# A change to a kernel

A Trainium2 kernel in Tile for eight cores. Each change is traced through the code before it is run; then its result is given, and at the end why.

## The inputs

From the reference program:

~~~python
kernel_name = 'mk_adj_ffn_d1_adj_r2_b35186'
~~~

The reference program's inputs, by name, type and shape, before any split over the cores:

~~~text
x: bfloat16 [10000, 128]
adj: bfloat16 [10000, 10000]
L0_gnn_item_feat: bfloat16 [10000, 128]
L0_gnn_W_item: bfloat16 [128, 128]
L0_gnn_b_item: bfloat16 [128]
L0_gnn_W_user: bfloat16 [128, 128]
L0_gnn_b_user: bfloat16 [128]
L0_ffn_Wg: bfloat16 [128, 8]
L0_ffn_bg: bfloat16 [8]
L0_ffn_bias: bfloat16 [8]
L0_ffn_W1: bfloat16 [8, 128, 256]
L0_ffn_b1: bfloat16 [8, 256]
L0_ffn_W2: bfloat16 [8, 256, 128]
L0_ffn_b2: bfloat16 [8, 128]
~~~

## The kernel

This version passes the check below.

~~~python
from contextlib import ExitStack
import concourse.tile as tile
from concourse import bass, mybir
from concourse.expressions import smax
from concourse.libnrt import CoreAddress, get_dma_mask_from_physical, logical_to_physical_core_id
BF = mybir.dt.bfloat16
F32 = mybir.dt.float32
U32 = mybir.dt.uint32
ACTF = mybir.ActivationFunctionType
ALU = mybir.AluOpType
POOL = mybir.EngineType.Pool
R = 1264
PRE = 112
QW = 2496
Q3 = 8720
N = 10000
EPS = 1e-5
GROUPS = [[0, 1], [2, 3], [4, 5], [6, 7], [8, 9]]
UNITS = [(0, 10), (10, 10), (20, 10), (30, 10)]
def input_shard_spec():
    return {}
def kernel(tc, ins, outs):
    import numpy as np
    nc = tc.nc
    adj, x, F = ins["adj"], ins["x"], ins["L0_gnn_item_feat"]
    out = outs[0]
    pid = nc.sync.partition_id()
    rowN = nc.sync.snap(pid * R, min_val=0, max_val=7 * R)
    rowP = nc.sync.snap(smax(pid * R - PRE, 0), min_val=0, max_val=7 * R - PRE)
    with ExitStack() as es:
        cpool = es.enter_context(tc.sbuf_pool(name="const", bufs=1))
        apool = es.enter_context(tc.sbuf_pool(name="adjp", bufs=6))
        tpool = es.enter_context(tc.sbuf_pool(name="tp", bufs=6))
        wpool = es.enter_context(tc.sbuf_pool(name="work", bufs=2))
        ps_g = es.enter_context(tc.psum_pool(name="psg", bufs=2))
        ps_h = es.enter_context(tc.psum_pool(name="psh", bufs=2))
        ps_y = es.enter_context(tc.psum_pool(name="psy", bufs=2))
        ps_m = es.enter_context(tc.psum_pool(name="psm", bufs=2))
        es.enter_context(tc.manual_schedule())
        def C(shape, dt, name):
            return cpool.tile(shape, dt, name=name)
        id_d = nc.inline_tensor(np.eye(128, dtype=mybir.dt.np(BF)), name="ident_d")
        io_d = nc.inline_tensor(np.tile(np.arange(8, dtype=np.float32), (128, 1)), name="iota_d")
        ident = C([128, 128], BF, "ident")
        iota = C([128, 8], F32, "iota")
        xt = C([128, 10, 128], BF, "xt")
        w2 = C([128, 2, 128], BF, "w2")
        ft = C([128, 40, 260], BF, "ft")
        bi = C([128, 128], BF, "bi")
        bu = C([1, 128], BF, "bu")
        ones = C([1, 128], BF, "ones")
        zer = C([128, 130], BF, "zer")
        brow = C([8, 256], BF, "brow")
        b2 = C([8, 128], BF, "b2")
        wg = C([128, 8], BF, "wg")
        gb2 = C([128, 2, 8], BF, "gb2")
        gb = C([128, 8], F32, "gb")
        W1 = C([128, 8, 256], BF, "W1")
        W2 = C([128, 8, 256], BF, "W2")
        at9 = [C([128, 4, 1280], BF, f"at9{c}") for c in range(2)]
        mhalf = C([128, 10], F32, "mhalf")
        nc.gpsimd.memset(mhalf[:], -0.5)
        nc.vector.memset(ft[:, :, 0:2], 1.0)
        nc.vector.memset(ft[:, :, 258:260], 1.0)
        nc.vector.memset(ones[:], 1.0)
        nc.vector.memset(zer[:], 0.0)
        for c in range(2):
            nc.gpsimd.memset(at9[c][:, 3, :].bitcast(U32), 0)
        recv = [C([128, 7, len(g) * 128], BF, f"recv{i}") for i, g in enumerate(GROUPS)]
        def urows(t):
            if t < 8:
                return (rowN + (t // 2) * 256 + t % 2, 2, 128)
            return (rowN + 1024, 1, 128) if t == 8 else (rowP, 1, PRE)
        nc.scalar.dma_start(out=ident[:], in_=id_d[:, :])
        nc.scalar.dma_start(out=w2[:, 0, :], in_=ins["L0_gnn_W_item"][:, :])
        nc.scalar.dma_start(out=w2[:, 1, :], in_=ins["L0_gnn_W_user"][:, :])
        def load_f(q):
            b0, nb = UNITS[q]
            for a in range(4):
                n = 9 if (q == 3 and a < 3) else nb
                c0 = a * QW + b0 * 64 if (a < 3 or b0 < 20) else Q3 + (b0 - 20) * 64
                nc.sync.dma_start(out=ft[32 * a:32 * a + 32, b0:b0 + n, 2:258],
                                    in_=F[c0:c0 + n * 64, :].rearrange("(b i t) d -> i b (t d)", i=32, t=2))
            if b0 == 20:
                nc.gpsimd.memset(ft[96:120, 20, :], 0.0)
        chunks = {}
        def load_chunk(t, c):
            at = apool.tile([128, 4, 1280], BF, name="at") if t < 9 else at9[c]
            r0, step, cnt = urows(t)
            for a in range(4):
                n = 1216 if (c == 1 and a < 3) else 1280
                c0 = a * QW + c * 1280 if (a < 3 or c == 0) else Q3
                if t < 9:
                    src = adj[bass.ds(r0, 128, step=step) if step > 1 else bass.ds(r0, 128), c0:c0 + n]
                    nc.sync.dma_start(out=at[32 * a:32 * a + 32, :, 0:n], in_=src.rearrange("(n u) j -> u n j", u=32))
                else:
                    src = adj[bass.ds(r0, 96), c0:c0 + n]
                    nc.sync.dma_start(out=at[32 * a:32 * a + 32, 0:3, 0:n], in_=src.rearrange("(n u) j -> u n j", u=32))
                    nc.sync.dma_start(out=at[32 * a:32 * a + 16, 3, 0:n], in_=adj[bass.ds(r0 + 96, 16), c0:c0 + n])
            chunks[t, c] = at
        load_f(0)
        for k in range(4):
            nc.sync.dma_start(out=xt[:, 2 * k:2 * k + 2, :], in_=x[bass.ds(rowN + 256 * k, 256), :].rearrange("(p j) d -> p j d", j=2))
        load_chunk(0, 0)
        load_f(1)
        nc.sync.dma_start(out=xt[:, 8, :], in_=x[bass.ds(rowN + 1024, 128), :])
        nc.vector.memset(xt[96:128, 9, :], 0.0)
        nc.sync.dma_start(out=xt[0:PRE, 9, :], in_=x[bass.ds(rowP, PRE), :])
        load_chunk(0, 1)
        load_f(2)
        load_f(3)
        nc.gpsimd.dma_start(out=bi[:], in_=ins["L0_gnn_b_item"][None, :].broadcast_to([128, 128]))
        nc.gpsimd.dma_start(out=bu[:], in_=ins["L0_gnn_b_user"][None, :])
        nc.gpsimd.dma_start(out=wg[:], in_=ins["L0_ffn_Wg"][:, :])
        nc.gpsimd.dma_start(out=gb2[:, 0, :], in_=ins["L0_ffn_bg"][None, :].broadcast_to([128, 8]))
        nc.gpsimd.dma_start(out=gb2[:, 1, :], in_=ins["L0_ffn_bias"][None, :].broadcast_to([128, 8]))
        nc.gpsimd.dma_start(out=iota[:], in_=io_d[:, :])
        nc.gpsimd.dma_start(out=brow[:], in_=ins["L0_ffn_b1"][:, :])
        nc.gpsimd.dma_start(out=b2[:], in_=ins["L0_ffn_b2"][:, :])
        WT = C([128, 2, 128], BF, "WT")
        p = ps_m.tile([128, 2, 128], BF, name="m_ps")
        for i in range(2):
            nc.tensor.transpose(p[:, i, :], w2[:, i, :], ident[:])
        nc.scalar.copy(out=WT[:], in_=p[:])
        b1T = C([128, 2, 8], F32, "b1T")
        xnT = C([128, 10, 128], BF, "xnT")
        def norm_stats(src, js, tag):
            nt = len(js)
            st = wpool.tile([128, nt, 6], F32, name=f"st{tag}")
            mv = wpool.tile([128, nt, 2], F32, name=f"mv{tag}")
            for i, j in enumerate(js):
                nc.vector.bn_stats(out=st[:, i, :], in_=src(j))
            for i in range(nt):
                nc.vector.bn_aggr(out=mv[:, i, :], in_=st[:, i, :])
            rs = wpool.tile([128, nt, 2], F32, name=f"rs{tag}")
            nc.gpsimd.tensor_scalar(out=mv[:, :, 1:2], in0=mv[:, :, 1:2], scalar1=EPS, scalar2=None, op0=ALU.add)
            nc.gpsimd.tensor_tensor(out=rs[:, :, 0:1], in0=mv[:, :, 1:2], in1=mhalf[:, 0:nt].unsqueeze(2), op=ALU.pow)
            nc.vector.scalar_tensor_tensor(out=rs[:, :, 1:2], in0=mv[:, :, 0:1], scalar=-1.0, in1=rs[:, :, 0:1], op0=ALU.mult, op1=ALU.mult)
            return rs
        def normalise(src, js, rs, tag):
            xn = wpool.tile([128, len(js), 128], BF, name=f"xn{tag}")
            for i, j in enumerate(js):
                nc.scalar.activation(out=xn[:, i, :], in_=src(j), func=ACTF.Identity, bias=rs[:, i, 1:2], scale=rs[:, i, 0:1])
            return xn
        def transpose_tiles(xn, n, dst):
            p = ps_m.tile([128, n, 128], BF, name="m_ps")
            for q in range(n):
                nc.tensor.transpose(p[:, q, :], xn[:, q, :], ident[:])
            nc.scalar.copy(out=dst, in_=p[:])
        def ln1_stages():
            st = []
            for js in ([0, 1, 2, 3], [4, 5, 6, 7], [8, 9]):
                d = {}
                def a(js=js, d=d):
                    d["rs"] = norm_stats(lambda j: xt[:, j, :], js, "a")
                    d["xn"] = normalise(lambda j: xt[:, j, :], js, d["rs"], "a")
                def b(js=js, d=d):
                    transpose_tiles(d["xn"], len(js), xnT[:, js[0]:js[-1] + 1, :])
                st += [a, b]
            def c():
                p = ps_m.tile([128, 2, 8], BF, name="m_ps")
                for k in range(2):
                    nc.tensor.transpose(p[:, k, :], brow[:, k:256:2], ident[0:8, 0:8])
                nc.scalar.copy(out=b1T[:], in_=p[:])
                nc.vector.tensor_add(out=gb[:], in0=gb2[:, 0, :], in1=gb2[:, 1, :])
            return st + [c]
        cc = es.enter_context(tc.collective(replica_groups=[list(range(8))], shared_outs=[r[:] for r in recv], sems=5))
        Ts = {}
        def transposes(t, q):
            at = chunks[t, q // 2]
            T = tpool.tile([128, 10, 4, 64], BF, name="T")
            s = (q % 2) * 640
            nb = 9 if q == 3 else 10
            nc.vector.transpose(T[:, 0:nb].rearrange("p b n u -> p n b u").bitcast(U32),
                                at[:, :, s:s + nb * 64].rearrange("p n (b u) -> p n b u", u=64).bitcast(U32))
            if q == 3:
                nc.vector.transpose(T[96:128, 9].bitcast(U32), at[96:128, :, 1216:1280].bitcast(U32))
            Ts[t, q] = T
        Gs = {}
        def matmuls(t, q):
            T = Ts[t, q]
            if q == 0:
                Gs[t] = ps_g.tile([128, 130], F32, name="G")
                nc.tensor.matmul(Gs[t][:], lhsT=zer[:, 0:128], rhs=zer[:], start=True, stop=False)
            G = Gs[t]
            for b in range(10):
                p0 = 96 if (q == 3 and b == 9) else 0
                v = T[p0:128, b].rearrange("p n (u t) -> p (n u) t", t=2)
                last = q == 3 and b == 9
                nc.tensor.matmul(G[:, 0:129], lhsT=v[:, :, 0], rhs=ft[p0:128, 10 * q + b, 1:130], start=False, stop=False)
                nc.tensor.matmul(G[:, 1:130], lhsT=v[:, :, 1], rhs=ft[p0:128, 10 * q + b, 130:259], start=False, stop=last)
        gsum = {}
        def drain(t):
            gt = wpool.tile([128, 128], BF, name=f"gt{t % 2}")
            nc.scalar.copy(out=gt[:], in_=Gs[t][:, 1:129])
            s = wpool.tile([128, 1], F32, name=f"s{t % 2}")
            nc.vector.reduce_sum(out=s[:], in_=Gs[t][:, 0:130:129], axis=mybir.AxisListType.X)
            gsum[t] = (gt, s)
        sent = {}
        def store(g, home, tgt):
            total = sum(bin(get_dma_mask_from_physical(logical_to_physical_core_id(home[0] + q, home[1]), tgt)).count("1") for q in range(1, 8))
            cc.wait_inc(cc.sems[g], total, acquire=[recv[g][:]])
            if g < 4:
                store_rows(R + 256 * g, 7, 256, recv[g][:])
            else:
                v = recv[g][:].rearrange("p s (j d) -> p s j d", j=2)
                store_rows(R + 1024, 7, 128, v[:, :, 0, :])
                store_rows(R - PRE, 7, 128, v[0:PRE, :, 1, :])
        def store_rows(r0, n, w, src):
            base = out[r0:N, :]
            dst = bass.AP(base.tensor, base.offset, [[w, src.shape[0]], [R * 128, n], [1, w]])
            nc.gpsimd.dma_start(out=dst, in_=src)
        def exchange(g, o):
            sent[g] = o
            for arm in tc.SwitchCoreId([POOL], n=128):
                r = arm.logical % 8
                home = arm.logical - r
                tgt = logical_to_physical_core_id(home, arm.node_id_4)
                if r:
                    peer = CoreAddress.from_physical(tgt)
                    mask = get_dma_mask_from_physical(arm.pa.phys, tgt)
                    cc.remote_dma(recv[g][:, r - 1, :], o[:].rearrange("p j d -> p (j d)"), remote_sem=cc.sems[g],
                                  pid=peer.pnc, routing_id=peer.rid, dma_engine_mask=mask)
                else:
                    if g == 0:
                        cc.wait_entry_barrier(synchronizes=[recv[0][:]])
                    if g < 4:
                        nc.gpsimd.dma_start(out=out[256 * g:256 * g + 256, :].rearrange("(p j) d -> p j d", j=2), in_=o[:])
                    else:
                        nc.gpsimd.dma_start(out=out[1024:1152, :], in_=o[:, 0, :])
                    for q in ([g - 1] if 0 < g < 4 else [3, 4] if g == 4 else []):
                        store(q, (home, arm.node_id_4), tgt)
        def post_stages(g, final):
            js = GROUPS[g]
            nt = len(js)
            U = nt * 128
            d = {}
            W = wpool.tile
            def p1():
                p = ps_m.tile([128, nt, 128], BF, name="m_ps")
                for i, t in enumerate(js):
                    nc.tensor.transpose(p[:, i, :], gsum[t][0][:], ident[:])
                d["gT"] = W([128, nt, 128], BF, name="gT")
                nc.scalar.copy(out=d["gT"][:], in_=p[:])
            def p2():
                p = ps_m.tile([128, nt, 128], F32, name="m_ps")
                z = W([128, nt, 128], F32, name="z")
                d["x1"] = W([128, nt, 128], F32, name="x1")
                for i, t in enumerate(js):
                    nc.tensor.matmul(p[:, i, :], lhsT=xnT[:, t, :], rhs=WT[:, 1, :], start=True, stop=False)
                    nc.tensor.matmul(p[:, i, :], lhsT=ones[:], rhs=bu[:], start=False, stop=False)
                    nc.tensor.matmul(p[:, i, :], lhsT=d["gT"][:, i, :], rhs=WT[:, 0, :], start=False, stop=True)
                for i, t in enumerate(js):
                    nc.vector.scalar_tensor_tensor(out=z[:, i, :], in0=bi[:], scalar=gsum[t][1][:, 0:1], in1=p[:, i, :], op0=ALU.mult, op1=ALU.add)
                nc.vector.scalar_tensor_tensor(out=d["x1"][:], in0=z[:], scalar=0.0, in1=xt[:, js[0]:js[-1] + 1, :], op0=ALU.max, op1=ALU.add)
            def p3():
                src = lambda i: d["x1"][:, i, :]
                rs = norm_stats(src, list(range(nt)), "b")
                d["xn2"] = normalise(src, list(range(nt)), rs, "b")
            def p4():
                d["xT2"] = W([128, nt, 128], BF, name="xT2")
                transpose_tiles(d["xn2"], nt, d["xT2"][:])
            def p5():
                p = ps_m.tile([128, nt, 8], F32, name="m_ps")
                for i in range(nt):
                    nc.tensor.matmul(p[:, i, :], lhsT=d["xT2"][:, i, :], rhs=wg[:], start=True, stop=True)
                L = W([128, nt, 8], F32, name="L")
                nc.vector.tensor_tensor(out=L[:], in0=p[:], in1=gb[:].unsqueeze(1).broadcast_to([128, nt, 8]), op=ALU.add)
                M8 = d["M8"] = W([128, nt, 8], F32, name="M8")
                I8 = d["I8"] = W([128, nt, 8], U32, name="I8")
                for i in range(nt):
                    nc.vector.max(out=M8[:, i, :], in_=L[:, i, :])
                    nc.vector.max_index(out=I8[:, i, :], in_max=M8[:, i, :], in_values=L[:, i, :])
            def p6():
                M8, I8 = d["M8"], d["I8"]
                ev = nc.vector if final else nc.gpsimd
                ws = W([128, nt, 4], F32, name="ws")
                ev.tensor_sub(out=ws[:, :, 0:1], in0=M8[:, :, 1:2], in1=M8[:, :, 0:1])
                nc.scalar.activation(out=ws[:, :, 3:4], in_=ws[:, :, 0:1], func=ACTF.Sigmoid)
                nc.scalar.activation(out=ws[:, :, 2:3], in_=ws[:, :, 0:1], func=ACTF.Sigmoid, scale=-1.0)
                IF = W([128, nt, 2], F32, name="IF")
                nc.vector.tensor_copy(out=IF[:], in_=I8[:, :, 0:2])
                cb = W([128, 2, nt, 8], F32, name="cb")
                nc.vector.tensor_tensor(out=cb[:], in0=iota[:].unsqueeze(1).unsqueeze(1).broadcast_to([128, 2, nt, 8]),
                                        in1=IF[:].rearrange("p n q -> p q n").unsqueeze(3).broadcast_to([128, 2, nt, 8]), op=ALU.is_equal)
                ev.tensor_tensor(out=cb[:], in0=cb[:], in1=ws[:, :, 2:4].rearrange("p n q -> p q n").unsqueeze(3).broadcast_to([128, 2, nt, 8]), op=ALU.mult)
                c = d["c"] = W([128, nt, 8], F32, name="c")
                ev.tensor_add(out=c[:], in0=cb[:, 0], in1=cb[:, 1])
                d["cbf"] = W([128, nt, 8], BF, name="cbf")
                ev.tensor_copy(out=d["cbf"][:], in_=c[:])
            def p7():
                p = ps_m.tile([8, nt, 128], BF, name="m_ps")
                for i in range(nt):
                    nc.tensor.transpose(p[:, i, :], d["cbf"][:, i, :], ident[:])
                d["cT"] = W([8, nt, 128], BF, name="cT")
                nc.scalar.copy(out=d["cT"][:], in_=p[:])
            def p8():
                p = ps_m.tile([128, nt, 128], F32, name="m_ps")
                for i in range(nt):
                    nc.tensor.matmul(p[:, i, :], lhsT=d["cT"][:, i, :], rhs=b2[:], start=True, stop=True)
                nc.vector.tensor_tensor(out=d["x1"][:], in0=d["x1"][:], in1=p[:], op=ALU.add)
                if not final:
                    d["ys"] = W([128, 8, nt, 128], BF, name="ys")
                d["o"] = W([128, nt, 128], BF, name="o")
            def ex(e):
                def run():
                    if e < 8:
                        ph = ps_h.tile([128, 2, U], F32, name="ph")
                        h = W([128, 2, U], BF, name="h")
                        for k in range(2):
                            nc.tensor.matmul(ph[:, k, :], lhsT=W1[:, e, k:256:2], rhs=d["xT2"][:].rearrange("p j u -> p (j u)"), start=True, stop=True)
                        for k in range(2):
                            nc.scalar.activation(out=h[:, k, :], in_=ph[:, k, :], func=ACTF.Relu, bias=b1T[:, k, e:e + 1], scale=1.0)
                        d["h", e] = h
                    if e > 0:
                        f = e - 1
                        h = d["h", f]
                        py = ps_y.tile([128, nt, 128], F32, name="py")
                        for i in range(nt):
                            for k in range(2):
                                nc.tensor.matmul(py[:, i, :], lhsT=h[:, k, 128 * i:128 * i + 128], rhs=W2[:, f, 128 * k:128 * k + 128], start=(k == 0), stop=(k == 1))
                        for i in range(nt):
                            c = d["c"][:, i, f:f + 1]
                            if final:
                                nc.vector.scalar_tensor_tensor(out=(d["o"] if f == 7 else d["x1"])[:, i, :], in0=py[:, i, :], scalar=c,
                                                               in1=d["x1"][:, i, :], op0=ALU.mult, op1=ALU.add)
                            else:
                                nc.scalar.activation(out=d["ys"][:, f, i, :], in_=py[:, i, :], func=ACTF.Copy, scale=c)
                return run
            def fin():
                if not final:
                    ys = d["ys"]
                    for w in (4, 2, 1):
                        nc.gpsimd.tensor_add(out=ys[:, 0:w], in0=ys[:, 0:w], in1=ys[:, w:2 * w])
                    nc.gpsimd.tensor_add(out=d["o"][:], in0=d["x1"][:], in1=ys[:, 0])
            def send():
                exchange(g, d["o"])
            return [p1, p2, p3, p4, p5, p6, p7, p8] + [ex(e) for e in range(9)] + [fin, send]
        units = [(t, q) for g in GROUPS for t in g for q in range(4)]
        pending = ln1_stages()
        left = 4
        transposes(*units[0])
        transposes(*units[1])
        loads = [(t, c) for g in GROUPS for t in g for c in range(2)][2:]
        for u, (t, q) in enumerate(units):
            if u % 2 == 0 and loads:
                load_chunk(*loads.pop(0))
            if u == 4:
                nc.sync.dma_start(out=W1[:], in_=ins["L0_ffn_W1"][:, :, :].rearrange("e d h -> d e h"))
                nc.sync.dma_start(out=W2[:], in_=ins["L0_ffn_W2"][:, :, :].rearrange("e (p c) d -> p e (c d)", c=2))
            if u + 2 < len(units):
                transposes(*units[u + 2])
            matmuls(t, q)
            n = -(-len(pending) // left) if left > 0 else len(pending)
            for _ in range(n):
                pending.pop(0)()
            left -= 1
            if q == 3:
                drain(t)
                g = next(i for i, js in enumerate(GROUPS) if t in js)
                if t == GROUPS[g][-1]:
                    assert not pending
                    pending = post_stages(g, g == len(GROUPS) - 1)
                    left = 7
        for s in pending:
            s()
~~~

## The check

Each version is built for the chip and then run in the instruction-level simulator with its race detector on. The run must end, and the outputs must be finite and agree with the reference within bounds. A version can fail by a data race, a semaphore race, a deadlock, NaN or inf, wrong values, a read of memory that it has not written, or a refusal by the build. The simulator fills memory that was never written with NaN and refuses most reads of bytes that still belong to an earlier tile. Tile gives a tile its slot at its first write; tiles of one tag take their slots in the order in which the code first writes them, while other ready work may be reordered; a deadlock over slots is found when the kernel is built.

## Change 1, to the kernel above

~~~diff
--- before.py
+++ after.py
@@ -15,7 +15,7 @@
 Q3 = 8720
 N = 10000
 EPS = 1e-5
-GROUPS = [[0, 1], [2, 3], [4, 5], [6, 7], [8, 9]]
+GROUPS = [[0, 1], [2, 3], [4, 5], [6, 7], [8], [9]]
 UNITS = [(0, 10), (10, 10), (20, 10), (30, 10)]
 def input_shard_spec():
     return {}
@@ -27,6 +27,9 @@
     pid = nc.sync.partition_id()
     rowN = nc.sync.snap(pid * R, min_val=0, max_val=7 * R)
     rowP = nc.sync.snap(smax(pid * R - PRE, 0), min_val=0, max_val=7 * R - PRE)
+    pid_a = nc.scalar.partition_id()
+    rowA = nc.scalar.snap(pid_a * R, min_val=0, max_val=7 * R)
+    rowPA = nc.scalar.snap(smax(pid_a * R - PRE, 0), min_val=0, max_val=7 * R - PRE)
     with ExitStack() as es:
         cpool = es.enter_context(tc.sbuf_pool(name="const", bufs=1))
         apool = es.enter_context(tc.sbuf_pool(name="adjp", bufs=6))
@@ -64,13 +67,11 @@
         nc.vector.memset(ft[:, :, 258:260], 1.0)
         nc.vector.memset(ones[:], 1.0)
         nc.vector.memset(zer[:], 0.0)
-        for c in range(2):
-            nc.gpsimd.memset(at9[c][:, 3, :].bitcast(U32), 0)
         recv = [C([128, 7, len(g) * 128], BF, f"recv{i}") for i, g in enumerate(GROUPS)]
         def urows(t):
             if t < 8:
                 return (rowN + (t // 2) * 256 + t % 2, 2, 128)
-            return (rowN + 1024, 1, 128) if t == 8 else (rowP, 1, PRE)
+            return (rowN + 1024, 1, 128) if t == 8 else (rowP, 1, 128)
         nc.scalar.dma_start(out=ident[:], in_=id_d[:, :])
         nc.scalar.dma_start(out=w2[:, 0, :], in_=ins["L0_gnn_W_item"][:, :])
         nc.scalar.dma_start(out=w2[:, 1, :], in_=ins["L0_gnn_W_user"][:, :])
@@ -84,31 +85,36 @@
             if b0 == 20:
                 nc.gpsimd.memset(ft[96:120, 20, :], 0.0)
         chunks = {}
-        def load_chunk(t, c):
-            at = apool.tile([128, 4, 1280], BF, name="at") if t < 9 else at9[c]
+        def load_part(t, c, o, w):
+            if (t, c) not in chunks:
+                chunks[t, c] = apool.tile([128, 4, 1280], BF, name="at") if t < 9 else at9[c]
+            at = chunks[t, c]
             r0, step, cnt = urows(t)
             for a in range(4):
-                n = 1216 if (c == 1 and a < 3) else 1280
-                c0 = a * QW + c * 1280 if (a < 3 or c == 0) else Q3
-                if t < 9:
-                    src = adj[bass.ds(r0, 128, step=step) if step > 1 else bass.ds(r0, 128), c0:c0 + n]
-                    nc.sync.dma_start(out=at[32 * a:32 * a + 32, :, 0:n], in_=src.rearrange("(n u) j -> u n j", u=32))
-                else:
-                    src = adj[bass.ds(r0, 96), c0:c0 + n]
-                    nc.sync.dma_start(out=at[32 * a:32 * a + 32, 0:3, 0:n], in_=src.rearrange("(n u) j -> u n j", u=32))
-                    nc.sync.dma_start(out=at[32 * a:32 * a + 16, 3, 0:n], in_=adj[bass.ds(r0 + 96, 16), c0:c0 + n])
-            chunks[t, c] = at
+                n = min(w, (1216 if (c == 1 and a < 3) else 1280) - o)
+                c0 = o + (a * QW + c * 1280 if (a < 3 or c == 0) else Q3)
+                src = adj[bass.ds(r0, 128, step=step) if step > 1 else bass.ds(r0, 128), c0:c0 + n]
+                nc.sync.dma_start(out=at[32 * a:32 * a + 32, :, o:o + n], in_=src.rearrange("(n u) j -> u n j", u=32))
+        def load_chunk(t, c):
+            if t in (0, 9):
+                for o in (0, 640):
+                    load_part(t, c, o, 640)
+            else:
+                load_part(t, c, 0, 1280)
+        load_part(0, 0, 0, 640)
         load_f(0)
+        load_part(0, 0, 640, 640)
         for k in range(4):
-            nc.sync.dma_start(out=xt[:, 2 * k:2 * k + 2, :], in_=x[bass.ds(rowN + 256 * k, 256), :].rearrange("(p j) d -> p j d", j=2))
-        load_chunk(0, 0)
+            nc.scalar.dma_start(out=xt[:, 2 * k:2 * k + 2, :], in_=x[bass.ds(rowA + 256 * k, 256), :].rearrange("(p j) d -> p j d", j=2))
+        nc.scalar.dma_start(out=xt[:, 8, :], in_=x[bass.ds(rowA + 1024, 128), :])
+        nc.scalar.dma_start(out=xt[:, 9, :], in_=x[bass.ds(rowPA, 128), :])
         load_f(1)
-        nc.sync.dma_start(out=xt[:, 8, :], in_=x[bass.ds(rowN + 1024, 128), :])
-        nc.vector.memset(xt[96:128, 9, :], 0.0)
-        nc.sync.dma_start(out=xt[0:PRE, 9, :], in_=x[bass.ds(rowP, PRE), :])
-        load_chunk(0, 1)
+        load_part(0, 1, 0, 640)
         load_f(2)
+        load_part(0, 1, 640, 640)
         load_f(3)
+        load_chunk(1, 0)
+        load_chunk(1, 1)
         nc.gpsimd.dma_start(out=bi[:], in_=ins["L0_gnn_b_item"][None, :].broadcast_to([128, 128]))
         nc.gpsimd.dma_start(out=bu[:], in_=ins["L0_gnn_b_user"][None, :])
         nc.gpsimd.dma_start(out=wg[:], in_=ins["L0_ffn_Wg"][:, :])
@@ -135,7 +141,8 @@
             rs = wpool.tile([128, nt, 2], F32, name=f"rs{tag}")
             nc.gpsimd.tensor_scalar(out=mv[:, :, 1:2], in0=mv[:, :, 1:2], scalar1=EPS, scalar2=None, op0=ALU.add)
             nc.gpsimd.tensor_tensor(out=rs[:, :, 0:1], in0=mv[:, :, 1:2], in1=mhalf[:, 0:nt].unsqueeze(2), op=ALU.pow)
-            nc.vector.scalar_tensor_tensor(out=rs[:, :, 1:2], in0=mv[:, :, 0:1], scalar=-1.0, in1=rs[:, :, 0:1], op0=ALU.mult, op1=ALU.mult)
+            nc.gpsimd.tensor_scalar(out=mv[:, :, 0:1], in0=mv[:, :, 0:1], scalar1=-1.0, scalar2=None, op0=ALU.mult)
+            nc.gpsimd.tensor_tensor(out=rs[:, :, 1:2], in0=mv[:, :, 0:1], in1=rs[:, :, 0:1], op=ALU.mult)
             return rs
         def normalise(src, js, rs, tag):
             xn = wpool.tile([128, len(js), 128], BF, name=f"xn{tag}")
@@ -164,7 +171,7 @@
                 nc.scalar.copy(out=b1T[:], in_=p[:])
                 nc.vector.tensor_add(out=gb[:], in0=gb2[:, 0, :], in1=gb2[:, 1, :])
             return st + [c]
-        cc = es.enter_context(tc.collective(replica_groups=[list(range(8))], shared_outs=[r[:] for r in recv], sems=5))
+        cc = es.enter_context(tc.collective(replica_groups=[list(range(8))], shared_outs=[r[:] for r in recv], sems=len(GROUPS)))
         Ts = {}
         def transposes(t, q):
             at = chunks[t, q // 2]
@@ -177,13 +184,13 @@
                 nc.vector.transpose(T[96:128, 9].bitcast(U32), at[96:128, :, 1216:1280].bitcast(U32))
             Ts[t, q] = T
         Gs = {}
-        def matmuls(t, q):
+        def matmuls(t, q, half):
             T = Ts[t, q]
-            if q == 0:
+            if q == 0 and half == 0:
                 Gs[t] = ps_g.tile([128, 130], F32, name="G")
                 nc.tensor.matmul(Gs[t][:], lhsT=zer[:, 0:128], rhs=zer[:], start=True, stop=False)
             G = Gs[t]
-            for b in range(10):
+            for b in range(5 * half, 5 * half + 5):
                 p0 = 96 if (q == 3 and b == 9) else 0
                 v = T[p0:128, b].rearrange("p n (u t) -> p (n u) t", t=2)
                 last = q == 3 and b == 9
@@ -194,7 +201,8 @@
             gt = wpool.tile([128, 128], BF, name=f"gt{t % 2}")
             nc.scalar.copy(out=gt[:], in_=Gs[t][:, 1:129])
             s = wpool.tile([128, 1], F32, name=f"s{t % 2}")
-            nc.vector.reduce_sum(out=s[:], in_=Gs[t][:, 0:130:129], axis=mybir.AxisListType.X)
+            j2 = wpool.tile([128, 2], F32, name=f"sj{t % 2}")
+            nc.scalar.activation(out=j2[:], in_=Gs[t][:, 0:130:129], func=ACTF.Copy, accum_out=s[:])
             gsum[t] = (gt, s)
         sent = {}
         def store(g, home, tgt):
@@ -202,10 +210,10 @@
             cc.wait_inc(cc.sems[g], total, acquire=[recv[g][:]])
             if g < 4:
                 store_rows(R + 256 * g, 7, 256, recv[g][:])
+            elif g == 4:
+                store_rows(R + 1024, 7, 128, recv[g][:])
             else:
-                v = recv[g][:].rearrange("p s (j d) -> p s j d", j=2)
-                store_rows(R + 1024, 7, 128, v[:, :, 0, :])
-                store_rows(R - PRE, 7, 128, v[0:PRE, :, 1, :])
+                store_rows(R - PRE, 7, 128, recv[g][0:PRE])
         def store_rows(r0, n, w, src):
             base = out[r0:N, :]
             dst = bass.AP(base.tensor, base.offset, [[w, src.shape[0]], [R * 128, n], [1, w]])
@@ -226,9 +234,9 @@
                         cc.wait_entry_barrier(synchronizes=[recv[0][:]])
                     if g < 4:
                         nc.gpsimd.dma_start(out=out[256 * g:256 * g + 256, :].rearrange("(p j) d -> p j d", j=2), in_=o[:])
-                    else:
+                    elif g == 4:
                         nc.gpsimd.dma_start(out=out[1024:1152, :], in_=o[:, 0, :])
-                    for q in ([g - 1] if 0 < g < 4 else [3, 4] if g == 4 else []):
+                    for q in ([g - 1] if 0 < g < 5 else [4, 5] if g == 5 else []):
                         store(q, (home, arm.node_id_4), tgt)
         def post_stages(g, final):
             js = GROUPS[g]
@@ -299,9 +307,6 @@
                 for i in range(nt):
                     nc.tensor.matmul(p[:, i, :], lhsT=d["cT"][:, i, :], rhs=b2[:], start=True, stop=True)
                 nc.vector.tensor_tensor(out=d["x1"][:], in0=d["x1"][:], in1=p[:], op=ALU.add)
-                if not final:
-                    d["ys"] = W([128, 8, nt, 128], BF, name="ys")
-                d["o"] = W([128, nt, 128], BF, name="o")
             def ex(e):
                 def run():
                     if e < 8:
@@ -335,32 +340,57 @@
                     nc.gpsimd.tensor_add(out=d["o"][:], in0=d["x1"][:], in1=ys[:, 0])
             def send():
                 exchange(g, d["o"])
-            return [p1, p2, p3, p4, p5, p6, p7, p8] + [ex(e) for e in range(9)] + [fin, send]
-        units = [(t, q) for g in GROUPS for t in g for q in range(4)]
-        pending = ln1_stages()
-        left = 4
-        transposes(*units[0])
-        transposes(*units[1])
-        loads = [(t, c) for g in GROUPS for t in g for c in range(2)][2:]
-        for u, (t, q) in enumerate(units):
-            if u % 2 == 0 and loads:
-                load_chunk(*loads.pop(0))
-            if u == 4:
-                nc.sync.dma_start(out=W1[:], in_=ins["L0_ffn_W1"][:, :, :].rearrange("e d h -> d e h"))
-                nc.sync.dma_start(out=W2[:], in_=ins["L0_ffn_W2"][:, :, :].rearrange("e (p c) d -> p e (c d)", c=2))
-            if u + 2 < len(units):
-                transposes(*units[u + 2])
-            matmuls(t, q)
-            n = -(-len(pending) // left) if left > 0 else len(pending)
-            for _ in range(n):
-                pending.pop(0)()
-            left -= 1
-            if q == 3:
-                drain(t)
-                g = next(i for i, js in enumerate(GROUPS) if t in js)
-                if t == GROUPS[g][-1]:
-                    assert not pending
-                    pending = post_stages(g, g == len(GROUPS) - 1)
-                    left = 7
-        for s in pending:
-            s()
+            def p23():
+                p2()
+                p3()
+            def p56():
+                if not final:
+                    d["ys"] = W([128, 8, nt, 128], BF, name="ys")
+                d["o"] = W([128, nt, 128], BF, name="o")
+                p5()
+                p6()
+            k = nt / 2
+            st = [(p1, 0.07 * nt, 0.5), (p23, 0.2 * nt, 1.8 + 0.7 * nt), (p4, 0.07 * nt, 0.5), (p56, 0.05 * nt, 0.0),
+                  (ex(0), 0.27 * k, 2.2), (p7, 0.07 * nt, 0.3), (ex(1), 0.54 * k, 0.4), (p8, 0.07 * nt, 0.4)]
+            st += [(ex(e), 0.54 * k, 0.3 + 0.9 * k) for e in range(2, 9)]
+            return st + [(fin, 0.0, 0.0), (send, 0.0, 0.0)]
+        hus = [(t, q, h) for t in range(10) for q in range(4) for h in range(2)]
+        loads = [(t, c) for t in range(2, 10) for c in range(2)]
+        active = [[0.0, [(f, 0.2, 0.8) for f in ln1_stages()]]]
+        transposes(0, 0)
+        transposes(0, 1)
+        now, nu = 0.0, 0
+        since = 0
+        while hus or active:
+            ready = [a for a in active if a[0] <= now]
+            if hus and (not ready or since == 0):
+                t, q, h = hus.pop(0)
+                u = 4 * t + q
+                if h == 0:
+                    if u % 2 == 0 and loads:
+                        load_chunk(*loads.pop(0))
+                    if u == 2:
+                        nc.sync.dma_start(out=W1[:], in_=ins["L0_ffn_W1"][:, :, :].rearrange("e d h -> d e h"))
+                        nc.sync.dma_start(out=W2[:], in_=ins["L0_ffn_W2"][:, :, :].rearrange("e (p c) d -> p e (c d)", c=2))
+                    if u + 2 < 40:
+                        transposes((u + 2) // 4, (u + 2) % 4)
+                matmuls(t, q, h)
+                now += 0.69
+                since = 1
+                if q == 3 and h == 1:
+                    drain(t)
+                    g = next(i for i, js in enumerate(GROUPS) if t in js)
+                    if t == GROUPS[g][-1]:
+                        active.append([now + 0.5, post_stages(g, g >= 4)])
+            else:
+                if not ready:
+                    ready = [min(active, key=lambda a: a[0])]
+                    now = ready[0][0]
+                a = ready[0]
+                f, cost, lat = a[1].pop(0)
+                f()
+                now += cost
+                a[0] = now + lat
+                since = 0
+                if not a[1]:
+                    active.remove(a)
~~~

### Trace

1. Hunks in order.
- `GROUPS` becomes six groups, the last two of one tile; `recv4` and `recv5` are half as wide.
- Row offsets `rowA`, `rowPA` are made on the scalar queue.
- The `at9` memsets go; `urows(9)` gives 128 rows.
- `load_part` splits loads; `x` moves to the scalar queue; the `xt` memset goes; chunks (1,0) and (1,1) load early.
- `norm_stats` makes `rs[:, :, 1:2]` on gpsimd.
- `sems=len(GROUPS)`; `matmuls` works in halves; `drain` sums with `accum_out` and a new tag `sj`.
- `store`/`exchange` are re-indexed; `ys`/`o` are made in `p56`.
- The driver becomes a simulated clock with a list `active` of several groups. All share `work` (bufs=2) and `psm`, `psh`, `psy` (bufs=2).

2. Loads. Are the removed memsets needed? `load_part(9, ...)` fills all four `n` blocks of 32 rows. For core 7, `rowP` = 8736 and the last row is 8863 < 10000; for core 0 rows are 0..127. `xt[:, 9, :]` is filled by 128 rows of `x`. In chunk 1 for a < 3, n is 640 then min(640, 1216-640) = 576, and `transposes` with q == 3 reads 9 blocks = 576 columns, plus 64 more only on partitions 96:128. That closes.

3. `at` slots (bufs=6). Chunks 0 to 3 are preloaded; at u=0 chunk 4, at u=2 chunk 5, at u=4 chunk 6, which needs chunk 0, read by transposes(0,0) and (0,1), already written in the code. `loads` has 16 entries, popped at u = 0, 2, ... 30. Chunk 4 is read at u=6. No slot cycle here.

4. New operands. gpsimd works on SBUF tiles `mv`, `rs` only. `accum_out` is on the scalar engine, which may read PSUM; the Trainium skill's ScalarE page says an ACTIVATE can give an accumulator output. `sj` adds a few bytes. `G[:, 0:130:129]` covers columns 0 and 129, both written by the zero matmul. Final groups have nt=1, so `o[:, 0, :]` and `recv[5][0:PRE]` fit.

5. Stage order in one group. `p56` precedes ex(0); ex(1) needs `c`, present; `p8` adds to `x1` after ex(1), and the additions commute. `h(e)` is written in ex(e) and read in ex(e+1): two slots for one group. A single group alone closes.

6. The question is how many groups are in flight. Clock for ln1: first stage ends 0.89, the seventh at 10.37, after 13 half-units. Half-unit 16 ends 12.44; g0 is ready at 12.94. g0: p1 13.27, p23 14.36, p4 17.95, p56 18.74, ex0 19.70, p7 22.60, ex1 23.83, p8 24.66. Half-unit 32 ends 25.35, so g1 joins while g0 still has ex2 to ex8. So groups overlap.

7. g0 with g1: g1 p23 ends 29.04 (two live `x1`), g0 ex7 36.27, g1 ex0 37.23, g0 ex8 38.46, g0 send at 40.53. At g1 ex0 the live `h` tiles are g0's h(7) and g1's h(0): two. It just fits.

8. g1 with g2: half-unit 48 ends 41.22. g2 p23 ends 47.80, after g0 is finished, so `x1` holds g1 and g2. g1 ex8 ends 57.22 and its fin and send follow by 59.29. Again two live.

9. The tail. Half-unit 64 ends 57.91, g3 ready 58.41. g2: p7 60.12, ex1 61.35, p8 62.18, ex2 63.41. g3 p1 64.24. Half-unit 72 (t=8) ends 64.93, g4 ready 65.43. Then g2 ex3 65.47, g3 p23 66.56 (`x1` live: g2, g3), g2 ex4 67.79, g4 p1 68.55, g2 ex5 69.78, g3 p4 70.61, g2 ex6 71.84, g3 p56 72.63. Half-unit 80 ends 73.32; g5 is ready at 73.82.

10. Then g2 ex7 ends 73.86 and sets g2 to 75.06. Ready at 73.86: g3, g4, g5. g3 ex0 ends 74.13. Next `ready[0]` is g4, and its stage is p23. It writes `d["x1"] = W([128, nt, 128], F32, name="x1")`: the third live `x1` in two slots. g2's `x1` is last read in g2's `fin`, `in0=d["x1"][:]`, and g3's in g3's `fin`; both lie later in the code. g5 p1 follows, then the clock jumps to 74.90 and g5 p23 writes a fourth `x1`, before even g2's ex8.

11. Can the release still arrive, since g2's `fin` runs on gpsimd and the write waits on vector? With `tc.manual_schedule()` the code order is kept per engine. g4's p3, in the same stage, issues `nc.gpsimd.tensor_scalar(out=mv...` after `bn_aggr` on vector, which reads `x1` of g4. g2's `fin` stands behind that on the gpsimd queue; the skill's PSUM page calls VectorE and GpSimdE queues strict FIFO. So: vector write of g4's `x1` waits for g2's `fin`; `fin` waits behind g4's `tensor_scalar`; that waits for `bn_aggr`, behind the `x1` write. A cycle.

12. Would reordering of ready work escape? g4 could then take g2's slot after g2's `fin`. g5's `x1` still needs a third release, and the next is g3's `fin` (or g4's last ex). g5's p4 is due near 77.6 and its ex(0) soon after, while g3, with ex stages 1.74 apart, needs until about 90. g4's ex stages run beside g5's as well. Tags are first written in code order, so g5's `ph` for ex(0) comes before the later `ph` tiles of g3 and g4. g5's `ph` needs `xT2`, hence g5's `x1`; g3's `fin` and g4's ex(8) need those later `ph`. The cycle remains.

13. Other places. `h` has the same trouble: with g3, g4 and g5 all in ex stages, each holds one `h` between stages, three in two slots. `exchange` for g4 may come before g3's, with `store(3)` on core 0 waiting for peers; peers with `r` nonzero do not wait, so nothing further arises there.

14. Weighing: loads, shapes, semaphore count and the new operands close. The order of stages is fixed by a clock at build time, so the third and fourth `x1` in two slots occur on every build. The forecast is a deadlock over slots, found when the kernel is built. The residual doubt lies in the hand-run clock, yet single-tile groups 4 and 5 arrive far sooner than group 3 can end, so a small slip in it would not help.

Verdict before the run: it deadlocks (chance of passing: 4 in 100).

### Result

The version deadlocked.

~~~text
concourse.bass_interp.DeadlockException: Deadlock detected!
Tile x1_2255 (needed by I-2260, InstTensorScalarPtr from kernel.py::263) is waiting for a slot of tag 'x1' (without tag= or offset=, a tile's tag is its name) of pool 'work' (bufs=2); all of that tag's slots are held by x1_1469, x1_2058.
If the tiles on a line above must be live at the same time, raise bufs= for their tag or give some of them another tag.
Core 0, ins I-2263, InstBNStats from kernel.py::138 deadlocked waiting for instruction I-2260, InstTensorScalarPtr from kernel.py::263 to complete in instruction I-2263
Core 0, ins I-2264, InstBNStatsAggregate from kernel.py::140 deadlocked waiting for instruction I-2263, InstBNStats from kernel.py::138 to complete in instruction I-2264
Core 0, ins I-2266, InstTensorScalarPtr from kernel.py::142 deadlocked waiting for instruction I-2264, InstBNStatsAggregate from kernel.py::140 to complete in instruction I-2266
Core 0, ins I-2267, InstTensorTensor from kernel.py::143 deadlocked waiting for instruction I-2266, InstTensorScalarPtr from kernel.py::142 to complete in instruction I-2267
Core 0, ins I-2267, InstTensorTensor from kernel.py::143 deadlocked waiting for instruction I-2264, InstBNStatsAggregate from kernel.py::140 to complete in instruction I-2267
Core 0, ins I-2268, InstTensorScalarPtr from kernel.py::144 deadlocked waiting for instruction I-2264, InstBNStatsAggregate from kernel.py::140 to complete in instruction I-2268
Core 0, ins I-2268, InstTensorScalarPtr from kernel.py::144 deadlocked waiting for instruction I-2267, InstTensorTensor from kernel.py::143 to start in instruction I-2268
Core 0, ins I-2269, InstTensorTensor from kernel.py::145 deadlocked waiting for instruction I-2268, InstTensorScalarPtr from kernel.py::144 to complete in instruction I-2269
Core 0, ins I-2269, InstTensorTensor from kernel.py::145 deadlocked waiting for instruction I-2267, InstTensorTensor from kernel.py::143 to complete in instruction I-2269
[cut]
~~~

## Trying a fix

Steps 10 and 11 found it: x1_2255, needed by I-2260, is group 4's tile; likely x1_1469 and x1_2058 are groups 2 and 3. BNStats I-2263 waits on I-2260. Final groups need their own tags; step 13's `h` also needs one per overlapping group.

~~~diff
--- before.py
+++ after.py
@@ -244,5 +244,6 @@
             U = nt * 128
             d = {}
-            W = wpool.tile
+            def W(shape, dt, name):
+                return wpool.tile(shape, dt, name=name + ("f" if final else ""))
             def p1():
                 p = ps_m.tile([128, nt, 128], BF, name="m_ps")
@@ -312,5 +313,5 @@
                     if e < 8:
                         ph = ps_h.tile([128, 2, U], F32, name="ph")
-                        h = W([128, 2, U], BF, name="h")
+                        h = W([128, 2, U], BF, name=f"h{g % 2}")
                         for k in range(2):
                             nc.tensor.matmul(ph[:, k, :], lhsT=W1[:, e, k:256:2], rhs=d["xT2"][:].rearrange("p j u -> p (j u)"), start=True, stop=True)
~~~

Groups 4 and 5 get two slots per `W` tag for themselves, except that their `cb` becomes `cbf` and shares that tag with the `cbf` of groups 0 to 3; by the trace's clock at most two of groups 0 to 3 overlap. Each group's `h` pair has its own tag among those live. The new tags add about 9 KB per partition, to roughly 201,000 bytes of about 212,992. Remaining risks are the hand-run clock, the space total, and a hidden fault in `accum_out` or in the reordered sends. Chance of passing: 77 in 100.

The patched version passed the check.

The run confirms that separate tags let the order be built; it was not run on a chip. The patch cures the fault for the check, keeps the interleaving and gives up SBUF space. "Final groups need their own tags" is too strong: the message names more slots as the other remedy. "`h` also needs one per overlapping group" is unproven and goes too far (see below); no run tested that hunk alone. `xnb`, still shared, rests on the same clock.

## Why change 1 failed

A tile of a full tag waits for a release, and with `tc.manual_schedule()` that release must not stand behind work which itself waits for the tile. The slot rule comes from the message and the queue order from the code. Before the change `assert not pending` made one group's stages end before the next group's began, so two slots per tag were enough. The `active` list removed that protection.

On a chip. The build stops while the instructions are being ordered, so no program exists and nothing reaches a chip.

The trace in hindsight. The forecast was right, and by the cause the message reports. Step 10 decided it, and step 11 closed the cycle; the clock values 47.80, 66.56, 74.13 and 73.86 recount exactly. Two details are false and change nothing: in step 11 it is `bn_stats` that reads `x1`, while `bn_aggr` reads `st`; and in step 12 the release that g5 would need is the second, not a third.

Step 13 names three groups with one `h` each between stages, which is more than two slots. Within a group, ex(e) writes a new `h` before the code reads the previous one, but that read is on TensorE and does not wait for the write, so one slot per group is enough. By that reading, the final groups' own tags already give `h` enough slots in the patched version, and the split by `g % 2` is a margin. The message does not name `h`.

Step 12's argument about g5 rested on an estimate (about 90) and is not settled by the message. The message does settle that no reordering rescued g4.

To carry over. When a driver begins interleaving groups that share tags, replay its order and count the live tiles of each tag from first write to last read against bufs, especially when the last groups are smaller and arrive sooner. Then check whether the releasing read stands behind the waiting group's work on its queue.
